# A change to a kernel

A Trainium2 kernel in raw Bass. Each change is traced through the code before it is run; then its result is given, and at the end why.

## The inputs

From the reference program:

~~~python
kernel_name = 'mk_macaron_d2_jaxref_r4_a6fd8c'
~~~

The reference program's inputs, by name, type and shape:

~~~text
L0_attn_hidden_states: float32 [2, 2048, 256]
L0_attn_in_proj_w: float32 [1024, 256]
L0_attn_conv_w: float32 [512, 1, 4]
L0_attn_conv_b: float32 [512]
L0_attn_x_proj_w: float32 [96, 512]
L0_attn_dt_proj_w: float32 [512, 64]
L0_attn_dt_proj_b: float32 [512]
L0_attn_dt_ln_w: float32 [64]
L0_attn_b_ln_w: float32 [16]
L0_attn_c_ln_w: float32 [16]
L0_attn_A_log: float32 [512, 16]
L0_attn_D: float32 [512]
L0_attn_out_proj_w: float32 [256, 512]
L0_ffn_W_exp: float32 [256, 1024]
L0_ffn_b_exp: float32 [1024]
L0_ffn_up_weights: float32 [10, 512, 2, 2]
L0_ffn_up_bias: float32 [1024]
L0_ffn_down_weights: float32 [10, 512, 2, 2]
L0_ffn_W_con: float32 [1024, 256]
L0_ffn_b_con: float32 [256]
L0_ffn_down_bias: float32 [256]
L1_attn_w_qkv: float32 [768, 256]
L1_attn_w_out: float32 [256, 256]
L1_ffn_gate_w: float32 [8, 256]
L1_ffn_fc1_w: float32 [8, 1024, 256]
L1_ffn_fc1_b: float32 [8, 1, 1024]
L1_ffn_fc2_w: float32 [8, 1024, 256]
L1_ffn_fc2_b: float32 [8, 1, 256]
~~~

## The kernel

This version passes the check below. Parts that the changes do not touch are left out, as marked.

~~~python
from contextlib import ExitStack
import concourse.bass as bass
from concourse import mybir
F32 = mybir.dt.float32
BF16 = mybir.dt.bfloat16
F32R = mybir.dt.float32r
I32 = mybir.dt.int32
ALU = mybir.AluOpType
ACT = mybir.ActivationFunctionType
AX = mybir.AxisListType
P = 128
BATCH, SEQ, D = 2, 2048, 256
TOK = BATCH * SEQ
KD = D // P
BLK = 512
NBLK = TOK // BLK
TPB = BLK // P
# ... lines 18 to 23 left out
INNER, STATE, TAPS, RANK = 512, 16, 4, 64
IB = INNER // P
XD = RANK + 2 * STATE
# ... lines 27 to 31 left out
QT = SEQ // P
# ... lines 33 to 37 left out
class Room:
    def __init__(self, nc, ctx, tag):
        self.nc, self.ctx, self.tag = nc, ctx, tag
    def sb(self, name, shape, dt=F32):
        return self.ctx.enter_context(self.nc.sbuf_tensor(f"{self.tag}_{name}", shape, dt))
    def ps(self, name, shape, dt=F32):
        return self.ctx.enter_context(self.nc.psum_tensor(f"{self.tag}_{name}", shape, dt))
    def sem(self, name):
        sem = self.nc.alloc_semaphore(f"{self.tag}_{name}")
        Room.sems.append(sem)
        return sem
# ... lines 49 to 53 left out
def tiles(dram, i, n=TPB):
    return dram[bass.ds(i * (n * P), n * P), :].rearrange("(j p) d -> p j d", p=P)
# ... lines 56 to 62 left out
def ln_vector(nc, dve, i, x, xn, stat, mv, s, n=TPB):
    ops = 3 * n + 2
    dve.wait_ge(s["x_loaded"], 16 * (i + 1))
# ... lines 66 to 72 left out
    nc.vector.tensor_scalar(mv[:, 0:n, 1], mv[:, 0:n, 1], LN_EPS, None, ALU.add).then_inc(s["ln"], 1)
    dve.wait_ge(s["rstd_ready"], i + 1)
    dve.wait_ge(s["xT_ps_ready"], KD * i)
    for j in range(n):
        nc.vector.tensor_scalar(xn[:, j, :], x[:, j, :], mv[:, j, 0:1], s["rstd"][:, j:j + 1],
                                ALU.subtract, ALU.mult).then_inc(s["ln"], 1)
# ... lines 79 to 82 left out
def ln_transpose(nc, pe, i, xn, xT_ps, ident, s, n=TPB):
    pe.wait_ge(s["ln"], (i + 1) * (3 * n + 2))
    pe.wait_ge(s["xT_ready"], KD * i)
    for k in range(KD):
        for j in range(n):
            t = nc.tensor.transpose(xT_ps[k][:, j * P:(j + 1) * P], xn[:, j, k * P:(k + 1) * P], ident[:])
        t.then_inc(s["xT_ps_ready"], 1)
def ln_high(nc, act, i, xT, xT_ps, s, used, count):
    for k in range(KD):
        act.wait_ge(s["xT_ps_ready"], KD * i + k + 1)
# ... lines 93 to 98 left out
def ln_room(r, n=TPB, split=True):
# ... lines 100 to 108 left out
    s = {k: r.sem(k) for k in ("x_loaded", "ln", "rstd_ready", "xT_ps_ready", "xT_high_ready", "xT_ready")}
    s["rstd"] = r.sb("rstd", [P, n])
    return x, xn, stat, mv, xT_ps, xT, s
def fold_block(nc, g, a):
    with ExitStack() as ctx:
# ... lines 114 to 124 left out
        base_in = r.sem("base_in")
        const_in = r.sem("const_in")
        w_in = [[r.sem(f"w_{n}_in{b}") for b in range(2)] for n in ("up", "down")]
        dv = r.sem("dv")
        rows = r.sem("rows")
        turned = r.sem("turned")
        biased = r.sem("biased")
        taken = r.sem("taken")
# ... lines 133 to 135 left out
        def _(sp):
# ... lines 137 to 139 left out
            for st in range(STAGES):
                for m, name in enumerate(("up_w", "down_w")):
# ... lines 142 to 144 left out
                    sp.dma_start(w[m][st % 2][:], a[name][st, :].partition_broadcast(P)).then_inc(w_in[m][st % 2], 16)
# ... lines 146 to 156 left out
        def _(dve):
            dve.wait_ge(base_in, 48)
            for st in range(STAGES):
                for m in range(2):
                    s = 2 ** st if m == 0 else 2 ** (STAGES - 1 - st)
                    dve.wait_ge(w_in[m][st % 2], 16 * (st // 2 + 1))
                    for k in range(KD):
# ... lines 164 to 168 left out
                        for i in range(2):
                            nc.vector.tensor_tensor(q[i], wi[:, i], si[:, i:i + 1].to_broadcast(list(q[i].shape)),
                                                    ALU.mult).then_inc(dv, 1)
                        dve.wait_ge(dv, n0 + 2)
                        nc.vector.tensor_tensor(do, q[0], q[1], ALU.add).then_inc(dv, 1)
# ... lines 174 to 176 left out
            nc.vector.tensor_tensor(con_bias[:, 0, :], con_bias[:, 0, :], con_bias[:, 1, :], ALU.add).then_inc(dv, 1)
            dve.wait_ge(dv, STAGES * PER + 2)
            nc.vector.tensor_scalar(g["half_bias"][:], con_bias[:, 0, :], 0.5, None, ALU.mult).then_inc(dv, 1)
# ... lines 180 to 182 left out
        def _(pool):
# ... lines 184 to 186 left out
            for st in range(STAGES):
                pool.wait_ge(w_in[0][st % 2], 16 * (st // 2 + 1))
# ... lines 189 to 192 left out
                for i in range(2):
                    nc.gpsimd.tensor_tensor(q[i], wi[:, i], si[:, i:i + 1].to_broadcast(list(q[i].shape)),
                                            ALU.mult).then_inc(rows, 1)
                pool.wait_ge(rows, st * 3 + 2)
                nc.gpsimd.tensor_tensor(do, q[0], q[1], ALU.add).then_inc(rows, 1)
            pool.wait_ge(rows, STAGES * 3)
            pool.wait_ge(const_in, 80)
            nc.gpsimd.tensor_tensor(row[1][:], row[0][:], up_bias[:], ALU.add).then_inc(rows, 1)
# ... lines 201 to 227 left out
def ffn_block(nc, tag, g, x_in, x_out):
    with ExitStack() as ctx:
# ... lines 230 to 238 left out
        w_high, w_low = r.sem("w_high"), r.sem("w_low")
        h_ps = [r.ps(f"h_ps{i}", [P, BLK]) for i in range(3)]
        y_ps = [r.ps(f"y_ps{i}", [P, BLK])[:, 0:D] for i in range(3)]
        xb_ready, h_ps_ready, hid_ready, low_ready, y_ps_ready, y_ready, stored = (
            r.sem(n) for n in ("xb_ready", "h_ps_ready", "hid_ready", "low_ready", "y_ps_ready", "y_ready", "stored"))
        block = ctx.enter_context(nc.Block())
        LAST = NBLK - 1
        @block.sync
        def _(sp):
            def load(i):
                sp.dma_start(x[:], tiles(x_in, i)).then_inc(s["x_loaded"], 16)
            def store(i):
                sp.wait_ge(y_ready, TPB * (i + 1))
                sp.dma_start(tiles(x_out, i), y[:]).then_inc(stored, 16)
# ... lines 253 to 259 left out
            sp.wait_ge(stored, 16 * NBLK)
        @block.gpsimd
        def _(pool):
            def biased(i):
                pool.wait_ge(s["x_loaded"], 16 * (i + 1))
                pool.wait_ge(y_ready, TPB * i)
                nc.gpsimd.tensor_tensor(xb[:], x[:], g["half_bias"][:].unsqueeze(1).to_broadcast([P, TPB, D]),
                                        ALU.add).then_inc(xb_ready, 1)
# ... lines 268 to 271 left out
        def _(dve):
            def take_y(i):
                dve.wait_ge(xb_ready, i + 1)
                dve.wait_ge(stored, 16 * i)
                for j in range(TPB):
                    dve.wait_ge(y_ps_ready, TPB * i + j + 1)
                    nc.vector.scalar_tensor_tensor(out=y[:, j, :], in0=y_ps[j % 3], scalar=0.5,
                                                   in1=xb[:, j, :], op0=ALU.mult, op1=ALU.add)\
                        .then_inc(y_ready, 1)
# ... lines 281 to 297 left out
        def _(act):
            def take_xT(i):
                ln_high(nc, act, i, xT, xT_ps, s, h_ps_ready, FM * i)
            def gelu(i):
                act.wait_ge(low_ready, FM * i)
                act.wait_ge(y_ps_ready, TPB * i)
                for m in range(FM):
                    act.wait_ge(h_ps_ready, FM * i + m + 1)
                    for h in (hid_high, hid):
                        nc.scalar.activation(h[:, m, :], h_ps[m % 3][:], ACT.Gelu, bias=g["b_up"][:, m:m + 1],
                                             scale=1.0).then_inc(hid_ready, 1)
# ... lines 309 to 311 left out
            with act.Fori(0, LAST) as i:
# ... lines 313 to 316 left out
        def _(pe):
# ... lines 318 to 325 left out
            def down(i):
                for j in range(TPB):
                    pe.wait_ge(y_ready, TPB * i + max(j - 2, 0))
# ... lines 329 to 336 left out
            with pe.Fori(0, LAST) as i:
# ... lines 338 to 342 left out
def inproj_block(nc, g, a, x_in, proj_T):
    with ExitStack() as ctx:
# ... lines 345 to 352 left out
        w_in, w_high, w_low, p_ps_ready, o_ready, padded = (
            r.sem(n) for n in ("w_in", "w_high", "w_low", "p_ps_ready", "o_ready", "padded"))
        stored = [r.sem(f"stored{h}") for h in range(2)]
        block = ctx.enter_context(nc.Block())
        LAST = NBLK - 1
        BPB = NBLK // BATCH
        PARTS = [(0, BPB, 0), (BPB, LAST, 1)]
        @block.sync
        def _(sp):
            out3 = proj_T.rearrange("(k p) t -> p k t", p=P)
            def load(i):
                sp.dma_start(x[:], tiles(x_in, i)).then_inc(s["x_loaded"], 16)
            def store(i, b):
                for h in range(2):
                    sp.wait_ge(o_ready, NM * i + (h + 1) * IB)
                    sp.dma_start(out3[:, h * IB:(h + 1) * IB, bass.ds(i * BLK + (b * (TAPS - 1) + 1), BLK)], o[h][:])\
                        .then_inc(stored[h], 16)
            load(0)
            sp.dma_start(w[:], a["in_proj_T"].rearrange("(k p) n -> p k n", p=P)).then_inc(w_in, 16)
# ... lines 372 to 376 left out
            for lo, hi, b in PARTS:
                with sp.Fori(lo, hi) as i:
# ... lines 379 to 383 left out
            sp.wait_ge(stored[0], 16 * NBLK)
            sp.wait_ge(stored[1], 16 * NBLK)
        @block.gpsimd
        def _(pool):
            with pool.Fori(0, NBLK) as i:
                ln_gpsimd(nc, pool, i, mv, s)
        @block.vector
        def _(dve):
# ... lines 392 to 395 left out
            with dve.Fori(1, NBLK) as i:
# ... lines 397 to 399 left out
        def _(act):
            def take_xT(i):
                ln_high(nc, act, i, xT, xT_ps, s, p_ps_ready, NM * i)
            def take(i):
                for m in range(NM):
                    if m % IB == 0:
                        act.wait_ge(stored[m // IB], 16 * i)
# ... lines 407 to 411 left out
                    t.then_inc(o_ready, 1)
            act.wait_ge(w_in, 16)
            nc.scalar.copy(ws[0][:], w[:]).then_inc(w_high, 1)
            take_xT(0)
            with act.Fori(0, LAST) as i:
# ... lines 417 to 420 left out
        def _(pe):
            def project(i):
                pe.wait_ge(s["xT_ready"], KD * (i + 1))
                for m in range(NM):
                    pe.wait_ge(o_ready, NM * i + max(m - 3, 0))
# ... lines 426 to 431 left out
            with pe.Fori(0, LAST) as i:
                project(i)
                ln_transpose(nc, pe, i + 1, xn, xT_ps, g["ident"], s)
            project(LAST)
def mamba_block(nc, g, a, x_in, proj_T, bc_T, x_out):
    with ExitStack() as ctx:
        r = Room(nc, ctx, "mam")
        QS = 4
        NQ = STATE // QS
        NG = NQ * IB
        conv_w = r.sb("conv_w", [P, IB, TAPS])
        conv_b = r.sb("conv_b", [P, IB])
        diag = r.sb("diag", [P, IB, TAPS, P])
        w_x = r.sb("w_x", [P, IB, XD])
        w_dt = r.sb("w_dt", [RANK, INNER])
        b_dt = r.sb("b_dt", [P, IB])
        ln_w = r.sb("ln_w", [XD, 1])
        skip = r.sb("skip", [P, IB])
        keep = r.sb("keep", [P, NBLK + 1])
        w_out = r.sb("w_out", [P, IB, D])
        hs = r.sb("hs", [P, IB, BLK + TAPS - 1])
        u = [r.sb(f"u{b}", [P, IB, BLK]) for b in range(2)]
# ... lines 454 to 462 stand in the diff
        Bq = [r.sb(f"Bq{b}", [P, QS, BLK]) for b in range(2)]
        Cq = [r.sb(f"Cq{b}", [P, QS, BLK]) for b in range(2)]
        dA = [r.sb(f"dA{b}", [P, QS, BLK]) for b in range(2)]
        dBu = [r.sb(f"dBu{b}", [P, QS, BLK]) for b in range(2)]
# ... lines 467 to 481 stand in the diff
        LAST = NBLK - 1
        NORM = 9
# ... lines 484 to 489 stand in the diff
                eng.wait_ge(s[name], value)
        def all_steps(eng, step, end):
            step(0, 0, True, False)
            with eng.Fori(0, (NBLK - 2) // 2) as i:
                step(i * 2 + 1, 1, False, False)
                step(i * 2 + 2, 0, False, False)
            step(LAST, LAST % 2, False, True)
            if end:
                end()
        @block.sync
        def _(sp):
            BPB = NBLK // BATCH
            def load_hs(n, b):
                wait(sp, "conv_ps_ready", IB * n)
                sp.dma_start(hs[:], proj3[:, 0:IB, bass.ds(n * BLK + b * (TAPS - 1), BLK + TAPS - 1)])\
                    .then_inc(s["hs_in"], 16)
            def load_quad(c, quad):
                G = c * NG + (quad - 2) * IB
                b = quad % 2
                rows = bc_T[quad * QS:quad * QS + QS, bass.ds(c * BLK + BLK, BLK)]
                wait(sp, "dBu_ready", G + IB)
                sp.dma_start(Bq[b][:], rows.partition_broadcast(P)).then_inc(B_in[b], 16)
                rows = bc_T[STATE + quad * QS:STATE + quad * QS + QS, bass.ds(c * BLK + BLK, BLK)]
                wait(sp, "hC_ready", G + IB)
                sp.dma_start(Cq[b][:], rows.partition_broadcast(P)).then_inc(C_in[b], 16)
            def store_bc(n):
                sp.wait_ge(s["xdT_ready"], n + 1)
# ... lines 517 to 539 stand in the diff
            for dst, name in ((conv_b, "conv_b"), (b_dt, "dt_bias"), (skip, "D")):
                sp.dma_start(dst[:], a[name]).then_inc(s["w_in"], 16)
            sp.dma_start(w_dt[:], a["dt_proj_T"]).then_inc(s["w_in"], 16)
            sp.dma_start(ln_w[:], a["xd_ln_w"]).then_inc(s["w_in"], 16)
            sp.dma_start(keep[:], a["keep"]).then_inc(s["w_in"], 16)
            load_hs(0, 0)
            store_bc(0)
# ... lines 547 to 559 stand in the diff
        def _(pool):
            def norms(n):
# ... lines 562 to 596 stand in the diff
            def take_xdT(n):
                act.wait_ge(s["xT_ps_ready"], n + 1)
# ... lines 599 to 645 stand in the diff
                dve.wait_ge(s["norm"], NORM * n + 5)
                nc.vector.tensor_scalar(ms[:, 0, :], ms[:, 0, :], 1.0 / RANK, RMS_EPS, ALU.mult, ALU.add)\
                    .then_inc(s["norm"], 1)
                nc.vector.tensor_scalar(ms[:, 1:3, :], ms[:, 1:3, :], 1.0 / STATE, RMS_EPS, ALU.mult, ALU.add)\
                    .then_inc(s["norm"], 1)
            def scale(n):
                dve.wait_ge(s["rms_ready"], n + 1)
                nc.vector.tensor_tensor(xd[:, :, 0:RANK], xd[:, :, 0:RANK],
                                        rms[:, 0, :].unsqueeze(2).to_broadcast([P, TPB, RANK]), ALU.mult)\
                    .then_inc(s["norm"], 1)
# ... lines 656 to 677 stand in the diff
                    dve.wait_ge(s["dBu_ready"], G + 1)
                    wait(dve, "y_summed", G - 1)
                    wait(dve, "kept", G)
                    for m in range(QS):
                        dve.wait_ge(s["dA_ready"], QS * G + m + 1)
                        nc.vector.tensor_tensor_scan(hb[:, m, :], dA[gi % 2][:, m, :], dBu[gi % 2][:, m, :],
                                                     h_last[:, gi, m:m + 1], ALU.mult, ALU.add)\
                            .then_inc(s["scanned"], 1)
                    dve.wait_ge(s["scanned"], QS * (G + 1))
                    nc.vector.tensor_tensor(h_last[:, gi, :], hb[:, :, BLK - 1], keep[:, bass.ds(c + 1, 1)]
                                            .to_broadcast([P, QS]), ALU.mult).then_inc(s["kept"], 1)
                    dve.wait_ge(s["kept"], G + 1)
# ... lines 690 to 707 stand in the diff
                for tap in range(TAPS):
                    nc.vector.tensor_scalar(diag[:, k, tap, :], g["ident"][:], conv_w[:, k, tap:tap + 1], None,
                                            ALU.mult).then_inc(s["diags"], 1)
# ... lines 711 to 735 stand in the diff
                                             start=(k == 0), stop=(k == IB - 1))
                t.then_inc(s["xd_ps_ready"], 1)
            def turn(n):
                pe.wait_ge(s["norm"], NORM * (n + 1))
                wait(pe, "xdT_ready", n)
# ... lines 741 to 763 stand in the diff
                for gi in range(NG):
                    k, quad, G = gi % IB, gi // IB, c * NG + gi
                    pe.wait_ge(s["hC_ready"], G + 1)
                    if quad == 0:
                        wait(pe, "y_ready", FIN * (IB * (c - 1) + k) + 1)
                    for m in range(QS):
# ... lines 770 to 791 stand in the diff
        stat = r.sb("stat", [P, NT, 6])
        mv = r.sb("mv", [P, NT + 1, 2])
        rstd = r.sb("rstd", [P, NT])
        xT = [r.sb(f"xT{b}", [P, KD, BLK]) for b in range(2)]
        w = r.sb("w", [P, KD, NE])
        x = r.sb("x", [P, NT, D])
        logits = r.sb("logits", [P, NT, NE])
        e = r.sb("e", [P, NT, NE])
        t = r.sb("t", [P, NT, NE])
        hot = r.sb("hot", [P, TOPK, NT, NE])
        best = r.sb("best", [P, TOPK, NT])
        m = r.sb("m", [P, NT])
        rank = r.sb("rank", [P, NE])
        first_slot = r.sb("first_slot", [P, NE])
        outside = r.sb("outside", [P, TOPK, NT])
        earlier = r.sb("earlier", [P, P])
        ones = r.sb("ones", [P, P])
        total = r.sb("total", [P, TOPK, NT, NE])
        upto = r.sb("upto", [P, TOPK, NT, NE])
        place = r.sb("place", [P, NT, NE])
        loc = r.sb("loc", [P, NT])
        slot = r.sb("slot", [P, NT])
        fits = r.sb("fits", [P, TOPK, NT])
# ... lines 815 to 819 left out
        x_loaded = [r.sem(f"x{i}_loaded") for i in range(NBLK)]
        (w_in, stats, rstds, normed, xT_full, xT_taken, l_full, l_taken, cleared, rt, exped, chosen, counted, placed,
         scattered) = (r.sem(n) for n in ("w_in stats rstds normed xT_full xT_taken l_full l_taken cleared rt "
# ... lines 823 to 826 left out
        def wait(eng, sem, value):
            if not (isinstance(value, int) and value <= 0):
                eng.wait_ge(sem, value)
        @block.sync
        def _(sp):
            for i in range(2):
                sp.dma_start(x[:, i * TPB:(i + 1) * TPB, :], tiles(x_in, i)).then_inc(x_loaded[i], 16)
            for dst, name in ((rank[:], "rank"), (first_slot[:], "first_slot"),
                              (outside[:].rearrange("p j t -> p (j t)"), "outside"),
                              (earlier[:], "earlier"), (ones[:], "ones")):
                sp.dma_start(dst, a[name]).then_inc(w_in, 16)
            sp.dma_start(w[:], a["gate_T"].rearrange("(k p) e -> p k e", p=P)).then_inc(w_in, 16)
            for i in range(2, NBLK):
                sp.dma_start(x[:, i * TPB:(i + 1) * TPB, :], tiles(x_in, i)).then_inc(x_loaded[i], 16)
# ... lines 841 to 844 left out
        def _(pool):
            for i in range(NBLK):
# ... lines 847 to 850 left out
            for j in range(TOPK):
                pool.wait_ge(placed, j + 1)
                for i in range(NT):
                    nc.gpsimd.indirect_dma_start(
                        out=slots_dram, out_offset=bass.IndirectOffsetOnAxis(ap=put[:, j, i:i + 1], axis=0),
# ... lines 856 to 859 left out
        def _(dve):
            def statistics(i):
                mine = range(i * TPB, (i + 1) * TPB)
                dve.wait_ge(x_loaded[i], 16)
# ... lines 864 to 871 left out
                nc.vector.tensor_scalar(var, var, LN_EPS, None, ALU.add).then_inc(stats, 1)
            def normalise(i):
                dve.wait_ge(rstds, i + 1)
                for j in range(i * TPB, (i + 1) * TPB):
                    ins = nc.vector.tensor_scalar(x[:, j, :], x[:, j, :], mv[:, j, 0:1], rstd[:, j:j + 1],
                                                  ALU.subtract, ALU.mult)
# ... lines 878 to 882 left out
            for i in range(NBLK):
                if i + 1 < NBLK:
# ... lines 885 to 888 left out
            take_logits(NBLK - 2)
            take_logits(NBLK - 1)
# ... lines 891 to 897 left out
            def choose(j):
                done(nc.vector.tensor_reduce(best[:, j, :], e[:], AX.X, ALU.max))
                done(nc.vector.tensor_tensor(t[:], e[:], over(best[:, j, :], NT), ALU.is_equal))
                done(nc.vector.tensor_tensor(t[:], t[:], rank[:].unsqueeze(1).to_broadcast([P, NT, NE]), ALU.mult))
# ... lines 902 to 904 left out
            def place_all(j):
                dve.wait_ge(counted, 2 * (j + 1))
                done(nc.vector.tensor_copy(total[:, j], total_ps[j]))
                for ex in range(NE):
                    start = upto[:, 0, NT - 1, ex:ex + 1] if j else 0.0
                    ins = nc.vector.tensor_tensor_scan(upto[:, j, :, ex], ones[:, 0:NT], total[:, j, :, ex], start,
                                                       ALU.mult, ALU.add)
# ... lines 912 to 914 left out
                done(nc.vector.tensor_tensor(place[:], place[:], before_ps[j], ALU.add))
                done(nc.vector.tensor_tensor(place[:], place[:], hot[:, j], ALU.mult))
                done(nc.vector.tensor_reduce(loc[:], place[:], AX.X, ALU.add))
                done(nc.vector.tensor_tensor(place[:], hot[:, j], first_slot[:].unsqueeze(1)
                                             .to_broadcast([P, NT, NE]), ALU.mult))
                done(nc.vector.tensor_reduce(slot[:], place[:], AX.X, ALU.add))
                done(nc.vector.tensor_tensor(slot[:], slot[:], loc[:], ALU.add))
                done(nc.vector.tensor_scalar(fits[:, j], loc[:], float(CAP), None, ALU.is_lt))
                done(nc.vector.tensor_tensor(slot[:], slot[:], fits[:, j], ALU.mult))
                done(nc.vector.tensor_copy(g["take"][:, j * NT:(j + 1) * NT], slot[:]))
                done(nc.vector.tensor_scalar(loc[:], fits[:, j], -1.0, 1.0, ALU.mult, ALU.add))
                done(nc.vector.tensor_tensor(loc[:], loc[:], outside[:, j], ALU.mult))
                done(nc.vector.tensor_tensor(loc[:], loc[:], slot[:], ALU.add))
                nc.vector.tensor_copy(put[:, j], loc[:]).then_inc(placed, 1)
            dve.wait_ge(l_taken, NBLK)
            dve.wait_ge(w_in, W_IN)
# ... lines 931 to 933 left out
            done(nc.vector.tensor_reduce(m[:], e[:], AX.X, ALU.add))
            done(nc.vector.reciprocal(m[:], m[:]))
            done(nc.vector.tensor_tensor(e[:], e[:], over(m[:], NT), ALU.mult))
# ... lines 937 to 959 left out
        def _(pe):
            def turn(i):
# ... lines 962 to 968 left out
            def gate(i):
# ... lines 970 to 976 left out
            pe.wait_ge(w_in, W_IN)
# ... lines 978 to 986 left out
def expert_block(nc, tag, g, a, slots_dram, done_dram):
    with ExitStack() as ctx:
# ... lines 989 to 1006 left out
        s = {n: r.sem(n) for n in names}
# ... lines 1008 to 1013 left out
        def _(sp):
            w1_v = a["fc1_T"].rearrange("(k p) n -> p k n", p=P)
            w2_v = a["fc2"].rearrange("(m p) d -> p m d", p=P)
            def load_w1(e):
                on(sp, "w1_split", e)
                sp.dma_start(w1[:], w1_v[:, :, bass.ds(e * EH, EH)]).then_inc(s["w1_in"], 16)
            def load_w2(e):
                on(sp, "w2_split", e)
                sp.dma_start(w2[:], w2_v[:, bass.ds(e * EM, EM), :]).then_inc(s["w2_in"], 16)
            def load_b1(e):
                on(sp, "hid_ready", 2 * EM * HPE * e)
                sp.dma_start(b1[:], a["b1"][bass.ds(e * P, P), :]).then_inc(s["b1_in"], 16)
            def load_b2(e):
                on(sp, "y_ready", TPB * HPE * e)
                sp.dma_start(b2[:], a["b2"][bass.ds(e * D, D)].partition_broadcast(P)).then_inc(s["b2_in"], 16)
            def load_x(i):
                on(sp, "xT_ps_ready", KD * i)
                sp.dma_start(x[:], tiles(slots_dram, i)).then_inc(s["x_in"], 16)
            def store(i):
                sp.wait_ge(s["y_ready"], TPB * (i + 1))
                sp.dma_start(tiles(done_dram, i), y[:]).then_inc(s["stored"], 16)
# ... lines 1035 to 1051 left out
            sp.wait_ge(s["stored"], 16 * STEPS)
# ... lines 1053 to 1072 left out
        def _(pe):
            def turn(i):
                pe.wait_ge(s["x_in"], 16 * (i + 1))
                on(pe, "xT_ready", KD * i)
                for k in range(KD):
# ... lines 1078 to 1080 left out
                    t.then_inc(s["xT_ps_ready"], 1)
# ... lines 1082 to 1115 left out
        def _(act):
            def high_xT(i):
                for k in range(KD):
                    act.wait_ge(s["xT_ps_ready"], KD * i + k + 1)
# ... lines 1120 to 1141 left out
        def _(dve):
# ... lines 1143 to 1150 left out
            def take_y(i, e):
                dve.wait_ge(s["b2_in"], 16 * (e + 1))
                on(dve, "stored", 16 * i)
                for j in range(TPB):
                    dve.wait_ge(s["y_ps_ready"], TPB * i + j + 1)
                    nc.vector.tensor_tensor(y[:, j, :], y_ps[j % 3], b2[:], ALU.add).then_inc(s["y_ready"], 1)
# ... lines 1157 to 1168 left out
def combine_block(nc, tag, g, x_in, done_dram, x_out):
    with ExitStack() as ctx:
# ... lines 1171 to 1174 left out
        x_loaded = [r.sem(f"x_loaded{b}") for b in range(2)]
        stored = [r.sem(f"stored{b}") for b in range(2)]
        fetched = [r.sem(f"fetched{b}") for b in range(NB)]
        added = r.sem("added")
        block = ctx.enter_context(nc.Block())
        @block.sync
        def _(sp):
            def load(i):
                if i >= 2:
                    sp.wait_ge(stored[i % 2], 16 * (i // 2))
                sp.dma_start(x[i % 2][:], tiles(x_in, i)).then_inc(x_loaded[i % 2], 16)
            load(0)
            load(1)
            for i in range(NBLK):
                sp.wait_ge(added, 2 * TPB * (i + 1))
                sp.dma_start(tiles(x_out, i), x[i % 2][:]).then_inc(stored[i % 2], 16)
                if i + 2 < NBLK:
                    load(i + 2)
            for b in range(2):
                sp.wait_ge(stored[b], 16 * (NBLK // 2))
# ... lines 1195 to 1206 left out
        def _(dve):
            for i in range(NT):
                b, t = i // TPB % 2, i % TPB
                dve.wait_ge(x_loaded[b], 16 * (i // TPB // 2 + 1))
                dve.wait_ge(fetched[i % NB], 32 * (i // NB + 1))
                for j in range(TOPK):
# ... lines 1213 to 1215 left out
                    nc.vector.scalar_tensor_tensor(out=x[b][:, t, :], in0=got[j][i % NB][:],
                                                   scalar=g["share"][:, c:c + 1], in1=x[b][:, t, :],
                                                   op0=ALU.mult, op1=ALU.add).then_inc(added, 1)
# ... lines 1219 to 1221 left out
def qkv_block(nc, g, a, qkv, x_in):
    with ExitStack() as ctx:
# ... lines 1224 to 1230 left out
        w_in, w_high, w_low, qk_full, qk_taken, v_full, v_taken, padded = (
            r.sem(n) for n in ("w_in", "w_high", "w_low", "qk_full", "qk_taken", "v_full", "v_taken", "padded"))
        block = ctx.enter_context(nc.Block())
        LAST = NBLK - 1
        BPB = NBLK // BATCH
# ... lines 1236 to 1238 left out
        def _(sp):
            sp.dma_start(x[:], tiles(x_in, 0)).then_inc(s["x_loaded"], 16)
            for name, t in w.items():
                sp.dma_start(t[:], a[name].rearrange("(k p) n -> p k n", p=P)).then_inc(w_in, 16)
            with sp.Fori(0, LAST) as i:
                sp.wait_ge(s["ln"], LN_OPS * (i + 1))
                sp.dma_start(x[:], tiles(x_in, i + 1)).then_inc(s["x_loaded"], 16)
# ... lines 1246 to 1272 left out
        def _(act):
# ... lines 1274 to 1281 left out
            act.wait_ge(w_in, 16 * 3)
# ... lines 1283 to 1317 left out
def attend_block(nc, g, a, qkv, x_in, x_out):
    with ExitStack() as ctx:
# ... lines 1320 to 1328 left out
        xr = r.sb("xr", [P, D])
# ... lines 1330 to 1357 left out
        s = {n: r.sem(n) for n in names}
        block = ctx.enter_context(nc.Block())
        LAST = NT - 1
        N_IN = 7
        def wait(eng, name, value):
            if not (isinstance(value, int) and value <= 0):
                eng.wait_ge(s[name], value)
# ... lines 1365 to 1376 left out
        def _(sp):
# ... lines 1378 to 1383 left out
            for dst, src in ((hmask[:], a["hmask"]), (identb[:], a["identb"]), (ones[0:1, :], a["ones_row"]),
# ... lines 1385 to 1387 left out
                sp.dma_start(dst, src).then_inc(s["w_in"], 16)
            def tile(t, p, b):
                wait(sp, "o_ready", t)
                sp.dma_start(xr[:], x_in[bass.ds(t * P, P), :]).then_inc(s["xr_in"], 16)
                if not is_first(t):
                    sp.dma_start(x_out[bass.ds((t - 1) * P, P), :], o[:]).then_inc(s["stored"], 16)
            all_tiles(sp, tile)
            sp.wait_ge(s["o_ready"], NT)
            sp.dma_start(x_out[LAST * P:NT * P, :], o[:]).then_inc(s["stored"], 16)
# ... lines 1397 to 1470 left out
                nc.vector.tensor_tensor(o[:], T_ps[1][:, 0:D], xr[:], ALU.add).then_inc(s["o_ready"], 1)
# ... lines 1472 to 1550 left out
        def _(pe):
# ... lines 1552 to 1562 left out
            def scores(t, p, b, gr):
                first = isinstance(t, int) and t % QT == 0
# ... lines 1565 to 1625 left out
            def project_out(t, last):
                pe.wait_ge(s["OT_taken"], t + 1)
                if not last:
                    pe.wait_ge(s["PT1_taken"], (t + 1) * NGR + 3)
                for k in range(KD):
                    m = nc.tensor.matmul(T_ps[1][:, 0:D], OT[:, k, :], wo_T[:, k, :],
                                         start=(k == 0), stop=(k == KD - 1))
                m.then_inc(s["out_ready"], 1)
# ... lines 1634 to 1638 left out
            def tile(t, p, b):
                last = is_last(t)
# ... lines 1641 to 1730 left out
    before = np.where((col >= row) | (col % SPARSE == 0), 0, NEG)
# ... lines 1732 to 1739 left out
        earlier=(row < col).astype(f32), ones=np.ones((P, P), f32),
# ... lines 1741 to 1759 left out
~~~

## The check

Each version is built for the chip and then run in the instruction-level simulator with its race detector on. The run must end, and the outputs must be finite and agree with the reference within bounds. A version can fail by a data race, a semaphore race, a deadlock, NaN or inf, wrong values, a read of memory that it has not written, or a refusal by the build. The simulator fills memory that was never written with NaN and refuses most reads of bytes that still belong to an earlier tile.

## Change 1, to the kernel above

~~~diff
--- before.py
+++ after.py
@@ -454,9 +454,9 @@
         dt = [r.sb(f"dt{b}", [P, IB, BLK]) for b in range(2)]
         dtu = [r.sb(f"dtu{b}", [P, IB, BLK]) for b in range(2)]
         soft = r.sb("soft", [P, IB, BLK])
-        gate = r.sb("gate", [P, IB, BLK])
+        gate = [r.sb(f"gate{b}", [P, IB, BLK]) for b in range(2)]
         xd = r.sb("xd", [P, TPB, XD])
-        xsq = r.sb("xsq", [P, TPB, XD])
+        xsq = soft[:].rearrange("p k t -> p (k t)")[:, 0:TPB * XD].rearrange("p (j f) -> p j f", j=TPB)
         ms = r.sb("ms", [P, 3, TPB])
         rms = r.sb("rms", [P, 3, TPB])
         xdT = r.sb("xdT", [XD, BLK])
@@ -467,15 +467,15 @@
         h = [r.sb(f"h{b}", [P, QS, BLK]) for b in range(2)]
         h_last = r.sb("h_last", [P, NG, QS])
         xr = r.sb("xr", [P, TPB, D])
-        o = r.sb("o", [P, TPB, D])
         y_ps = [r.ps(f"y_ps{k}", [P, BLK]) for k in range(IB)]
         rot_ps = [r.ps(f"rot_ps{k}", [P, BLK]) for k in range(2)]
         xd_ps = r.ps("xd_ps", [P, TPB, P])
         xT_ps = r.ps("xT_ps", [P, BLK])
-        names = ("w_in hs_in gate_in x_loaded conv_ps_ready u_ready xd_ps_ready norm rms_ready xT_ps_ready "
+        names = ("w_in hs_in x_loaded conv_ps_ready u_ready xd_ps_ready norm rms_ready xT_ps_ready "
                  "xdT_ready bc_stored dt_ps_ready softened dtu_ready dA_ready dBu_ready scanned kept hC_ready "
                  "y_summed y_ready o_ps_ready o_ready stored diags").split()
         s = {n: r.sem(n) for n in names}
+        gate_in = [r.sem(f"gate_in{b}") for b in range(2)]
         B_in = [r.sem(f"B_in{b}") for b in range(2)]
         C_in = [r.sem(f"C_in{b}") for b in range(2)]
         block = ctx.enter_context(nc.Block())
@@ -484,6 +484,9 @@
         SOFT = 2 * IB + 2
         FIN = 2
         W_IN = 16 * 9
+        out_ps = [xd_ps[:].rearrange("p j f -> p (j f)")[:, j * D:(j + 1) * D] for j in range(2)]
+        AT = dict(conv=(0, 1, 3, 4), out=(2, 10), silu=(3, 6), x_proj=5, norms=6, pool_norms=8, scale=7, turn=7,
+                  xdT=9, dt_proj=(8, 9), soften=(10, 11), soft_exp=11, soft_log=12, take_out=(4, 12))
         proj3 = proj_T.rearrange("(k p) t -> p k t", p=P)
         def wait(eng, name, value):
             if not (isinstance(value, int) and value <= 0):
@@ -517,23 +520,25 @@
                 sp.dma_start(bc_T[:, bass.ds(n * BLK + BLK, BLK)], xdT[RANK:XD, :]).then_inc(s["bc_stored"], 16)
             def store_out(c):
                 sp.wait_ge(s["o_ready"], TPB * (c + 1))
-                sp.dma_start(tiles(x_out, c), o[:]).then_inc(s["stored"], 16)
-            def step(c, q, first, last, b, bn):
-                if not last:
-                    load_hs(c + 1, bn)
-                wait(sp, "y_ready", FIN * IB * c)
-                sp.dma_start(gate[:], proj3[:, IB:2 * IB, bass.ds(c * BLK + b * (TAPS - 1) + 1, BLK)])\
-                    .then_inc(s["gate_in"], 16)
+                sp.dma_start(tiles(x_out, c), xr[:]).then_inc(s["stored"], 16)
+            def step(c):
+                b = c // BPB
+                if c < LAST:
+                    load_hs(c + 1, (c + 1) // BPB)
+                wait(sp, "o_ps_ready", TPB * (c - 1))
+                sp.dma_start(gate[c % 2][:], proj3[:, IB:2 * IB, bass.ds(c * BLK + b * (TAPS - 1) + 1, BLK)])\
+                    .then_inc(gate_in[c % 2], 16)
                 load_quad(c, 2)
-                if not first:
-                    store_out(c - 1)
-                wait(sp, "o_ready", TPB * c)
-                sp.dma_start(xr[:], tiles(x_in, c)).then_inc(s["x_loaded"], 16)
                 load_quad(c, 3)
-                if not last:
+                if c < LAST:
                     store_bc(c + 1)
                     sp.wait_ge(s["bc_stored"], 16 * (c + 2))
                     load_quad(c + 1, 0)
+                if c:
+                    store_out(c - 1)
+                    sp.wait_ge(s["stored"], 16 * c)
+                sp.dma_start(xr[:], tiles(x_in, c)).then_inc(s["x_loaded"], 16)
+                if c < LAST:
                     load_quad(c + 1, 1)
             for dst, name in ((conv_w, "conv_w"), (w_x, "x_proj_T"), (w_out, "out_proj_T")):
                 sp.dma_start(dst[:], a[name].rearrange("(k p) n -> p k n", p=P)).then_inc(s["w_in"], 16)
@@ -547,13 +552,8 @@
             sp.wait_ge(s["bc_stored"], 16)
             load_quad(0, 0)
             load_quad(0, 1)
-            step(0, 0, True, False, 0, 0)
-            with sp.Fori(1, BPB - 1) as c:
-                step(c, 0, False, False, 0, 0)
-            step(BPB - 1, 0, False, False, 0, 1)
-            with sp.Fori(BPB, LAST) as c:
-                step(c, 0, False, False, 1, 1)
-            step(LAST, 0, False, True, 1, 1)
+            for c in range(NBLK):
+                step(c)
             store_out(LAST)
             sp.wait_ge(s["stored"], 16 * NBLK)
         @block.gpsimd
@@ -562,35 +562,40 @@
                 pool.wait_ge(s["norm"], NORM * n + 7)
                 nc.gpsimd.tensor_tensor(rms[:].rearrange("p g j -> p (g j)"), ms[:].rearrange("p g j -> p (g j)"),
                                         g["minus_half"][:, 0:3 * TPB], ALU.pow).then_inc(s["rms_ready"], 1)
-            def make_dt(n, p):
-                pool.wait_ge(s["softened"], SOFT * (n + 1))
-                nc.gpsimd.tensor_tensor(dt[p][:], dt[p][:], soft[:], ALU.add).then_inc(s["dtu_ready"], 1)
-                wait(pool, "dBu_ready", NG * (n - 1))
-                pool.wait_ge(s["dtu_ready"], 2 * n + 1)
-                nc.gpsimd.tensor_tensor(dtu[p][:], dt[p][:], u[p][:], ALU.mult).then_inc(s["dtu_ready"], 1)
+            def make_dt(n, p, k):
+                if k == 0:
+                    pool.wait_ge(s["softened"], SOFT * (n + 1))
+                    wait(pool, "dBu_ready", NG * (n - 1))
+                nc.gpsimd.tensor_tensor(dt[p][:, k, :], dt[p][:, k, :], soft[:, k, :], ALU.add)\
+                    .then_inc(s["dtu_ready"], 1)
+                pool.wait_ge(s["dtu_ready"], 2 * (IB * n + k) + 1)
+                nc.gpsimd.tensor_tensor(dtu[p][:, k, :], dt[p][:, k, :], u[p][:, k, :], ALU.mult)\
+                    .then_inc(s["dtu_ready"], 1)
             def step(c, q, first, last):
                 for gi in range(NG):
                     k, quad, G = gi % IB, gi // IB, c * NG + gi
                     if gi % IB == 0:
                         pool.wait_ge(B_in[quad % 2], 16 * (2 * c + quad // 2 + 1))
-                    if gi == 0:
-                        pool.wait_ge(s["dtu_ready"], 2 * (c + 1))
+                    if quad == 0:
+                        pool.wait_ge(s["dtu_ready"], 2 * (IB * c + k + 1))
                     wait(pool, "scanned", QS * (G - 1))
                     nc.gpsimd.tensor_tensor(dBu[gi % 2][:], Bq[quad % 2][:],
                                             dtu[q][:, k:k + 1, :].to_broadcast([P, QS, BLK]), ALU.mult)\
                         .then_inc(s["dBu_ready"], 1)
-                    if gi == 7 and not last:
+                    if gi == AT["pool_norms"] and not last:
                         norms(c + 1)
-                    if gi == 13 and not last:
-                        make_dt(c + 1, 1 - q)
+                    if gi >= NG - IB and not last:
+                        make_dt(c + 1, 1 - q, gi - (NG - IB))
             norms(0)
-            make_dt(0, 0)
+            for k in range(IB):
+                make_dt(0, 0, k)
             all_steps(pool, step, None)
         @block.scalar
         def _(act):
-            def make_u(n, p):
-                wait(act, "o_ps_ready", TPB * (n - 1))
-                for k in range(IB):
+            def make_u(n, p, half):
+                if half == 0:
+                    wait(act, "y_ready", FIN * IB * (n - 1))
+                for k in (2 * half, 2 * half + 1):
                     act.wait_ge(s["conv_ps_ready"], IB * n + k + 1)
                     nc.scalar.activation(u[p][:, k, :], rot_ps[k % 2][:], ACT.Silu, bias=conv_b[:, k:k + 1],
                                          scale=1.0).then_inc(s["u_ready"], 1)
@@ -599,47 +604,63 @@
                 wait(act, "dt_ps_ready", IB * n)
                 wait(act, "bc_stored", 16 * n)
                 nc.scalar.activation(xdT[:], xT_ps[0:XD, :], ACT.Copy, scale=ln_w[:, 0:1]).then_inc(s["xdT_ready"], 1)
-            def softplus(n, p):
-                wait(act, "dtu_ready", 2 * n)
-                for k in range(IB):
+            def soften(n, p, half):
+                if half == 0:
+                    wait(act, "dtu_ready", 2 * IB * n)
+                    act.wait_ge(s["norm"], NORM * n + 5)
+                for k in (2 * half, 2 * half + 1):
                     act.wait_ge(s["dt_ps_ready"], IB * n + k + 1)
                     nc.scalar.activation(soft[:, k, :], rot_ps[k % 2][:], ACT.Abs, bias=b_dt[:, k:k + 1], scale=1.0)\
                         .then_inc(s["softened"], 1)
                     nc.scalar.activation(dt[p][:, k, :], rot_ps[k % 2][:], ACT.Relu, bias=b_dt[:, k:k + 1], scale=1.0)\
                         .then_inc(s["softened"], 1)
+            def soft_exp(n):
                 act.wait_ge(s["softened"], SOFT * n + 2 * IB)
                 nc.scalar.activation(soft[:], soft[:], ACT.Exp, scale=-1.0).then_inc(s["softened"], 1)
+            def soft_log(n):
                 act.wait_ge(s["softened"], SOFT * n + 2 * IB + 1)
                 nc.scalar.activation(soft[:], soft[:], ACT.Ln, bias=1.0).then_inc(s["softened"], 1)
             def step(c, q, first, last):
                 for gi in range(NG):
                     k, quad, G = gi % IB, gi // IB, c * NG + gi
-                    if gi == 0:
-                        act.wait_ge(s["dtu_ready"], 2 * (c + 1))
+                    if quad == 0:
+                        act.wait_ge(s["dtu_ready"], 2 * (IB * c + k) + 1)
                     wait(act, "scanned", QS * (G - 1))
                     for m in range(QS):
                         n = quad * QS + m
                         nc.scalar.activation(dA[gi % 2][:, m, :], dt[q][:, k, :], ACT.Exp,
                                              scale=g["neg_A"][:, k, n:n + 1]).then_inc(s["dA_ready"], 1)
-                    if gi == 3 and not last:
-                        make_u(c + 1, 1 - q)
-                    if gi == 9 and not last:
+                    if last:
+                        continue
+                    for half in range(2):
+                        if gi == AT["silu"][half]:
+                            make_u(c + 1, 1 - q, half)
+                        if gi == AT["soften"][half]:
+                            soften(c + 1, 1 - q, half)
+                    if gi == AT["xdT"]:
                         take_xdT(c + 1)
-                    if gi == 11 and not last:
-                        softplus(c + 1, 1 - q)
+                    if gi == AT["soft_exp"]:
+                        soft_exp(c + 1)
+                    if gi == AT["soft_log"]:
+                        soft_log(c + 1)
             act.wait_ge(s["w_in"], W_IN)
-            make_u(0, 0)
+            make_u(0, 0, 0)
+            make_u(0, 0, 1)
             take_xdT(0)
-            softplus(0, 0)
+            soften(0, 0, 0)
+            soften(0, 0, 1)
+            soft_exp(0)
+            soft_log(0)
             all_steps(act, step, None)
         @block.vector
         def _(dve):
             def norms(n):
                 dve.wait_ge(s["xd_ps_ready"], n + 1)
                 wait(dve, "xT_ps_ready", n)
+                wait(dve, "dtu_ready", 2 * IB * n)
                 nc.vector.tensor_copy(xd[:], xd_ps[:, :, 0:XD]).then_inc(s["norm"], 1)
                 dve.wait_ge(s["norm"], NORM * n + 1)
-                nc.vector.tensor_tensor(xsq[:], xd[:], xd[:], ALU.mult).then_inc(s["norm"], 1)
+                nc.vector.tensor_tensor(xsq, xd[:], xd[:], ALU.mult).then_inc(s["norm"], 1)
                 dve.wait_ge(s["norm"], NORM * n + 2)
                 for i, (lo, hi) in enumerate(((0, RANK), (RANK, RANK + STATE), (RANK + STATE, XD))):
                     nc.vector.tensor_reduce(ms[:, i, :], xsq[:, :, lo:hi], AX.X, ALU.add).then_inc(s["norm"], 1)
@@ -656,22 +677,21 @@
                 bc = xd[:, :, RANK:XD].rearrange("p j (g n) -> p j g n", g=2)
                 nc.vector.tensor_tensor(bc, bc, rms[:, 1:3, :].rearrange("p g j -> p j g").unsqueeze(3)
                                         .to_broadcast([P, TPB, 2, STATE]), ALU.mult).then_inc(s["norm"], 1)
-            def finish(c, q, k):
+            def finish(c, q, k, half):
                 dve.wait_ge(s["y_summed"], NG * c + NG - IB + k + 1)
                 nc.vector.scalar_tensor_tensor(out=u[q][:, k, :], in0=u[q][:, k, :], scalar=skip[:, k:k + 1],
                                                in1=y_ps[k][:], op0=ALU.mult, op1=ALU.add).then_inc(s["y_ready"], 1)
                 dve.wait_ge(s["y_ready"], FIN * (IB * c + k) + 1)
-                dve.wait_ge(s["gate_in"], 16 * (c + 1))
-                nc.vector.tensor_tensor(u[q][:, k, :], u[q][:, k, :], gate[:, k, :], ALU.mult)\
+                dve.wait_ge(gate_in[q], 16 * (half + 1))
+                nc.vector.tensor_tensor(gate[q][:, k, :], u[q][:, k, :], gate[q][:, k, :], ALU.mult)\
                     .then_inc(s["y_ready"], 1)
-            def take_out(c):
+            def take_out(c, pair):
                 dve.wait_ge(s["x_loaded"], 16 * (c + 1))
-                wait(dve, "stored", 16 * c)
-                for j in range(TPB):
-                    dve.wait_ge(s["o_ps_ready"], TPB * c + j + 1)
-                    nc.vector.tensor_tensor(o[:, j, :], rot_ps[j % 2][:, 0:D], xr[:, j, :], ALU.add)\
+                dve.wait_ge(s["o_ps_ready"], TPB * c + 2 * pair + 2)
+                for j in (2 * pair, 2 * pair + 1):
+                    nc.vector.tensor_tensor(xr[:, j, :], out_ps[j % 2], xr[:, j, :], ALU.add)\
                         .then_inc(s["o_ready"], 1)
-            def step(c, q, first, last):
+            def step(c, q, first, last, half):
                 for gi in range(NG):
                     k, quad, G = gi % IB, gi // IB, c * NG + gi
                     hb = h[gi % 2]
@@ -690,18 +710,25 @@
                     dve.wait_ge(C_in[quad % 2], 16 * (2 * c + quad // 2 + 1))
                     nc.vector.tensor_tensor(hb[:], hb[:], Cq[quad % 2][:], ALU.mult).then_inc(s["hC_ready"], 1)
                     if gi == 0 and not first:
-                        finish(c - 1, 1 - q, IB - 1)
-                    if gi == 3 and not first:
-                        take_out(c - 1)
-                    if gi == 6 and not last:
+                        finish(c - 1, 1 - q, IB - 1, half if q else half - 1)
+                    for pair in range(2):
+                        if gi == AT["take_out"][pair] and not first:
+                            take_out(c - 1, pair)
+                    if gi == AT["norms"] and not last:
                         norms(c + 1)
-                    if gi == 8 and not last:
+                    if gi == AT["scale"] and not last:
                         scale(c + 1)
                     if gi >= NG - 3:
-                        finish(c, q, gi - (NG - 3))
-            def end():
-                finish(LAST, LAST % 2, IB - 1)
-                take_out(LAST)
+                        finish(c, q, gi - (NG - 3), half)
+            def steps():
+                step(0, 0, True, False, 0)
+                with dve.Fori(0, (NBLK - 2) // 2) as i:
+                    step(i * 2 + 1, 1, False, False, i)
+                    step(i * 2 + 2, 0, False, False, i + 1)
+                step(LAST, LAST % 2, False, True, LAST // 2)
+                finish(LAST, LAST % 2, IB - 1, LAST // 2)
+                take_out(LAST, 0)
+                take_out(LAST, 1)
             dve.wait_ge(s["w_in"], W_IN)
             nc.vector.memset(h_last[:], 0.0).then_inc(s["diags"], 1)
             for k in range(IB):
@@ -711,25 +738,23 @@
             dve.wait_ge(s["diags"], 1 + IB * TAPS)
             norms(0)
             scale(0)
-            all_steps(dve, step, end)
+            steps()
         @block.tensor
         def _(pe):
-            def convolve(n):
+            def convolve(n, k):
                 pe.wait_ge(s["hs_in"], 16 * (n + 1))
-                for k in range(IB):
-                    if k >= 2:
-                        pe.wait_ge(s["u_ready"], IB * n + k - 1)
-                    else:
-                        wait(pe, "o_ready", TPB * (n - 1))
-                    if k < 2:
-                        wait(pe, "softened", SOFT * n)
-                    for tap in range(TAPS):
-                        t = nc.tensor.matmul(rot_ps[k % 2][:], diag[:, k, tap, :], hs[:, k, tap:tap + BLK],
-                                             start=(tap == 0), stop=(tap == TAPS - 1))
-                    t.then_inc(s["conv_ps_ready"], 1)
+                if k >= 2:
+                    pe.wait_ge(s["u_ready"], IB * n + k - 1)
+                else:
+                    wait(pe, "softened", SOFT * n)
+                for tap in range(TAPS):
+                    t = nc.tensor.matmul(rot_ps[k % 2][:], diag[:, k, tap, :], hs[:, k, tap:tap + BLK],
+                                         start=(tap == 0), stop=(tap == TAPS - 1))
+                t.then_inc(s["conv_ps_ready"], 1)
             def project_x(n, p):
                 pe.wait_ge(s["u_ready"], IB * (n + 1))
                 wait(pe, "norm", NORM * (n - 1) + 1)
+                wait(pe, "o_ready", TPB * (n - 2) + 2)
                 for j in range(TPB):
                     for k in range(IB):
                         t = nc.tensor.matmul(xd_ps[:, j, 0:XD], u[p][:, k, j * P:(j + 1) * P], w_x[:, k, :],
@@ -741,23 +766,23 @@
                 for j in range(TPB):
                     t = nc.tensor.transpose(xT_ps[0:XD, j * P:(j + 1) * P], xd[:, j, :], g["ident"][:])
                 t.then_inc(s["xT_ps_ready"], 1)
-            def project_dt(n):
+            def project_dt(n, half):
                 pe.wait_ge(s["xdT_ready"], n + 1)
-                for k in range(IB):
+                for k in (2 * half, 2 * half + 1):
                     if k < 2:
                         pe.wait_ge(s["u_ready"], IB * n + k + 3)
                     else:
                         pe.wait_ge(s["softened"], SOFT * n + 2 * (k - 1))
                     nc.tensor.matmul(rot_ps[k % 2][:], w_dt[:, k * P:(k + 1) * P], xdT[0:RANK, :],
                                      start=True, stop=True).then_inc(s["dt_ps_ready"], 1)
-            def project_out(c, q, last=False):
+            def project_out(c, q, pair, last=False):
                 pe.wait_ge(s["y_ready"], FIN * IB * (c + 1))
-                for j in range(TPB):
-                    if not last and j < 2:
-                        pe.wait_ge(s["softened"], SOFT * (c + 2))
-                    wait(pe, "o_ready", TPB * c + max(j - 1, 0))
+                if not last:
+                    pe.wait_ge(s["norm"], NORM * (c + 1 + pair) + 1)
+                wait(pe, "o_ready", TPB * c + 2 * pair)
+                for j in (2 * pair, 2 * pair + 1):
                     for k in range(IB):
-                        t = nc.tensor.matmul(rot_ps[j % 2][:, 0:D], u[q][:, k, j * P:(j + 1) * P], w_out[:, k, :],
+                        t = nc.tensor.matmul(out_ps[j % 2], gate[q][:, k, j * P:(j + 1) * P], w_out[:, k, :],
                                              start=(k == 0), stop=(k == IB - 1))
                     t.then_inc(s["o_ps_ready"], 1)
             def step(c, q, first, last):
@@ -770,22 +795,30 @@
                         t = nc.tensor.matmul(y_ps[k][:], g["ident"][:], h[gi % 2][:, m, :],
                                              start=(quad == 0 and m == 0), stop=(quad == NQ - 1 and m == QS - 1))
                     t.then_inc(s["y_summed"], 1)
-                    if gi == 1 and not first:
-                        project_out(c - 1, 1 - q)
-                    if gi == 2 and not last:
-                        convolve(c + 1)
-                    if gi == 5 and not last:
+                    for pair in range(2):
+                        if gi == AT["out"][pair] and not first:
+                            project_out(c - 1, 1 - q, pair, last and pair == 1)
+                    if last:
+                        continue
+                    if gi in AT["conv"]:
+                        convolve(c + 1, AT["conv"].index(gi))
+                    if gi == AT["x_proj"]:
                         project_x(c + 1, 1 - q)
-                    if gi == 8 and not last:
+                    if gi == AT["turn"]:
                         turn(c + 1)
-                    if gi == 10 and not last:
-                        project_dt(c + 1)
+                    for half in range(2):
+                        if gi == AT["dt_proj"][half]:
+                            project_dt(c + 1, half)
             pe.wait_ge(s["diags"], 1 + IB * TAPS)
-            convolve(0)
+            for k in range(IB):
+                convolve(0, k)
             project_x(0, 0)
             turn(0)
-            project_dt(0)
-            all_steps(pe, step, lambda: project_out(LAST, LAST % 2, True))
+            project_dt(0, 0)
+            project_dt(0, 1)
+            all_steps(pe, step, None)
+            project_out(LAST, LAST % 2, 0, True)
+            project_out(LAST, LAST % 2, 1, True)
 def route_block(nc, tag, g, a, x_in, slots_dram):
     with ExitStack() as ctx:
         r = Room(nc, ctx, tag)
~~~

### Trace

1. The hunks, in order.
 - Buffers: `gate` becomes two tensors, `xsq` becomes a view of `soft`, and `o` is gone.
 - Semaphores: `gate_in` becomes a pair.
 - PSUM: `out_ps` views the `xd_ps` bank as two halves of 256 columns. `AT` sets the slots.
 - SP: the loop is unrolled over `range(NBLK)`. The gate wait moves to `o_ps_ready`, and `xr` is stored and reloaded.
 - Pool: `make_dt` runs per k at gi 12..15, and rms moves to gi 8.
 - ACT: silu and soften come in halves, with exp and log split off.
 - DVE: norms gains a `dtu_ready` wait, finish writes `gate[q]`, take_out comes in pairs, and scale moves to gi 7.
 - PE: convolve runs per k, dt_proj in halves, and project_out in pairs into the `xd_ps` bank.

2. Space. `gate` adds 8192 B, `xsq` frees 1536 and `o` frees 4096, so growth is 2560 B per partition. The tensors with printed shapes come to roughly 184 KiB. The room of the persistent `g` is left out, so no full total forms. PSUM keeps 4+2+1+1 = 8 banks. There is one more semaphore.

3. Do x_proj and out collide in the `xd_ps` bank? In step c, PE runs out pair 0 of c-1 at gi 2. It needs `norm` >= 9c+1 (the copy of block c) and `o_ready` >= 4(c-1). At gi 5 project_x(c+1) needs `norm` >= 9c+1 and `o_ready` >= 4(c-1)+2, so pair 0 has been read out. At gi 10 pair 1 needs `norm` >= 9(c+1)+1, so the copy of c+1 is done, and `o_ready` >= 4(c-1)+2. The next pair 0 needs `o_ready` >= 4c. DVE waits `o_ps_ready` >= 4(c-1)+2*pair+2, so both matmul groups of a pair end before it reads. Every PE/DVE handover of the bank is ordered.

4. Ends of that chain. At c=0, project_x(1) waits -2, which is skipped, and no out precedes it. At c=7, pair 0 waits `norm` >= 64 and norms(7) supplies it. Pair 1 has last=True. The trailing calls for block 7 wait `o_ready` 28 and 30, and take_out(7,0) supplies 30. The groups run one after another, so a start that clears the bank's bits (the Trainium skill's PSUM page) hurts no open group.

5. `xsq` over `soft`: it covers 384 of the 512 elements of k=0. Could DVE write while Pool still reads block n-1's `soft`? norms waits `dtu_ready` >= 8n, and each k gives 2 increments with 4 k, so that is all of n-1. Could ACT's Abs overwrite the view before the reductions end? soften half 0 waits `norm` >= 9n+5, which is copy, square and three reductions. Half 1 follows on the FIFO. Both sides are covered.

6. `gate`. The load for c waits `o_ps_ready` >= 4(c-1), so both pairs of c-2 have read `gate[c%2]`. finish writes only after `gate_in[q]` >= 16*(half+1). For c=1 (i=0) half is 0; for c=2 it is 1 and its finish(1) uses half-1 = 0; for c=7 half is 3, and finish(6) uses 3. Each is c//2+1 loads. Load c+2 depends on the outputs of c, so one transfer at a time uses each semaphore.

7. `xr` in place. SP does store_out(c-1), waits `stored` >= 16c, then loads c. take_out(c) waits `x_loaded` >= 16(c+1). store_out waits `o_ready` >= 4(c+1). Block 0 loads with no earlier user.

8. `u`. make_u(c+1) half 0 waits `y_ready` >= 8c, so finish(c-1) is over, and project_out now reads `gate`, not `u`. Pool's read of `u` for c-1 precedes dBu, the scan and finish.

9. `dt`/`dtu` per k. ACT quad 0 waits 2(4c+k)+1; Pool quad 0 waits 2(4c+k+1). All increments come from one Pool queue, with the add-to-mult wait present. Can mult k-1 and add k confuse the count? The skill lists GpSimd as FIFO per Q7 core, and an instruction completes only when all cores have finished, so the counts rise in issue order. `dtu[p]` reuse waits `dBu_ready` 16(n-1). Later quads come after quad 0 on the same queue.

10. `rot_ps`. conv k=0,1 wait `softened` >= 10n; k=2,3 wait `u_ready` 4n+1 and 4n+2. dt_proj k=0,1 wait 4n+3 and 4n+4; k=2,3 wait `softened` 10n+2 and 10n+4, one Abs and Relu pair each. Since out left this bank, dropping convolve's `o_ready` wait loses nothing.

11. Deadlock, first half of step c.
 - PE gi 3 (conv2) waits on silu half 0 after dA 3. That needs conv0 and conv1 (PE gi 0, 1), scans through gi 1, and finish(c-1) at DVE gi 0.
 - PE gi 5 waits on silu half 1 after dA 6, which needs scans through gi 4. Those need y_summed through gi 2, and PE has them. It also needs take_out at DVE gi 4, fed by PE gi 2.
 - DVE gi 6 norms waits on PE gi 5, whose y_summed precedes project_x.

12. The moved scale: DVE gi 7 waits on rms at Pool gi 8. dBu 8 needs scans through gi 6 and `B_in` of quad 2. SP loads that after dBu_ready 16c+4, and the gate wait on PE step c-1 gi 10 is already past. Scans 6 and 7 precede scale, so there is no cycle.

13. Second half. turn (PE gi 7) waits on scale; ACT gi 9 needs scans through gi 7; PE gi 9 waits on ACT gi 10, which needs scans through gi 8 and hence y_summed through gi 6. DVE gi 12 needs PE gi 10. Pool gi 12 waits on soft_log at ACT gi 12, needing scans through gi 10. All go forward.

14. SP order. load_quad(c,3) needs gi 7's hC, issued before scale. store_bc needs ACT gi 9; load_quad(c+1,0) needs gi 11; store_out(c-1) needs DVE gi 12; load_quad(c+1,1) needs gi 15. load_hs(c+2) follows and feeds PE gi 0 of the next step. None of these waits on something SP issues later.

15. Operands. GpSimd touches SBUF only. take_out has one PSUM input. Matmul output is fp32 within one bank. Loop variables do not shadow DVE's `half`.

16. Weighing. The riskiest access is project_out pair 1 in the `xd_ps` bank beside norms' copy; `pe.wait_ge(s["norm"], NORM * (c + 1 + pair) + 1)` closes it. Residual doubt lies in the unseen space total and omitted lines. The forecast is a pass.

Verdict before the run: it passes the check (chance of passing: 88 in 100).

### Result

The version passed the check.

## Why change 1 passed

A near version failed with a data race:

~~~text
PsumBankConflict: PSUM bank conflict (core 0): DVE READ(mam_xd_ps) and the earlier PE WRITE(mam_xd_ps) both use PSUM bank 6, partitions 0-31, and nothing orders them: the earlier instruction is PE instruction #1860 and engine DVE is only synchronized with PE instructions through #1856.
Prior Instruction I-5094 :  PE Matmult out=[dt.float32@mam_xd_ps_set+256:[[512, 128], [1, 256]]] in=[dt.float32@mam_w_out_set+768:[[1024, 128], [1, 256]], dt.float32@mam_gate0_set+1664:[[2048, 128], [1, 128]]] start_tensor_calc=False stop_tensor_calc=True tile_size=(128, 128) tile_position=(0, 0)  update:S[mam_o_ps_ready]++1
[cut]
~~~

From that version to this one:

~~~diff
--- before.py
+++ after.py
@@ -688,6 +688,6 @@
             def take_out(c, pair):
                 dve.wait_ge(s["x_loaded"], 16 * (c + 1))
+                dve.wait_ge(s["o_ps_ready"], TPB * c + 2 * pair + 2)
                 for j in (2 * pair, 2 * pair + 1):
-                    dve.wait_ge(s["o_ps_ready"], TPB * c + j + 1)
                     nc.vector.tensor_tensor(xr[:, j, :], out_ps[j % 2], xr[:, j, :], ALU.add)\
                         .then_inc(s["o_ready"], 1)
~~~

The risky place is the `xd_ps` bank. `out_ps` puts both 256-column halves of the output product in the one bank that also holds the x projection, so PE writing half 1 while DVE reads half 0 is a conflict although the columns are disjoint. The Trainium skill's PSUM page states this rule by bank and quadrant, and the message applies it.

`dve.wait_ge(s["o_ps_ready"], TPB * c + 2 * pair + 2)` stands before the loop, so both groups of a pair have ended before the first read. In the other direction, `wait(pe, "o_ready", TPB * c + 2 * pair)` and project_x's `TPB * (n - 2) + 2` keep PE out until the pair has been read, and the `norm` waits keep it out until the copy has been made.

The near version waited `TPB * c + j + 1` inside the loop, so the j=0 read needed only the first group. Its message fits exactly: the pending write goes to `mam_xd_ps_set+256` and reads gate0 at 1664 = 3*512 + 128 and w_out at 768 = 3*256. That is the last matmul (k=3) of j=1. DVE was synchronized through #1856, four matmuls before #1860, which is the end of j=0.

The trace in hindsight. The forecast was right. Step 3 decided it: "both matmul groups of a pair end before it reads" names the very order whose loss raised the near version's conflict. The recount agrees: 2560 B of growth, about 183.5 KiB of printed shapes, `norm` 64 at c=7, and `o_ready` 28 and 30 at the end. The pass settles the open space total of step 2, which rested on the left-out tensors of `g`, and the deadlock traces of steps 11 to 14 for the simulator. Chip runs of this version: not run.

To carry over. When two accumulation outputs are moved into halves of one PSUM bank and PE writes both with no wait for a read between them, check that the reader waits for the last matmul of both halves before its first read, and that PE waits for both reads before writing the bank again.
